# A change to a kernel

A Trainium2 kernel in raw Bass for eight cores. Each change is traced through the code before it is run; then its result is given, and at the end why.

## The inputs

From the reference program:

~~~python
kernel_name = 'mk_decoder_postln_d1_seqx_r8_da0a43'
~~~

The reference program's inputs, by name, type and shape, before any split over the cores:

~~~text
x: float32 [16, 128, 256]
ctx_2048: float32 [16, 128, 256]
L0_attn_Wq: float32 [256, 256]
L0_attn_bq: float32 [256]
L0_attn_Wk: float32 [64, 256]
L0_attn_bk: float32 [64]
L0_attn_Wv: float32 [64, 256]
L0_attn_bv: float32 [64]
L0_attn_Wo: float32 [256, 256]
L0_attn_bo: float32 [256]
L0_xattn_ln_w: float32 [256]
L0_xattn_ln_b: float32 [256]
L0_xattn_wq: float32 [2048, 256]
L0_xattn_wq_scale: float32 []
L0_xattn_q_in_scale: float32 [256]
L0_xattn_wqx: float32 [2048, 256]
L0_xattn_wqx_scale: float32 []
L0_xattn_qx_in_scale: float32 [256]
L0_xattn_wk: float32 [1024, 256]
L0_xattn_wk_scale: float32 []
L0_xattn_k_in_scale: float32 [256]
L0_xattn_wv: float32 [1024, 256]
L0_xattn_wv_scale: float32 []
L0_xattn_v_in_scale: float32 [256]
L0_xattn_w_kv_x: float32 [2048, 256]
L0_xattn_qln_w: float32 [128]
L0_xattn_qln_b: float32 [128]
L0_xattn_kln_w: float32 [128]
L0_xattn_kln_b: float32 [128]
L0_xattn_qxln_w: float32 [128]
L0_xattn_qxln_b: float32 [128]
L0_xattn_kxln_w: float32 [128]
L0_xattn_kxln_b: float32 [128]
L0_xattn_wproj: float32 [256, 4096]
L0_xattn_proj_w_scale: float32 []
L0_xattn_proj_in_scale: float32 []
L0_xattn_proj_smooth: float32 [4096]
L0_ffn_gate_w: float32 [32, 256]
L0_ffn_Wg: float32 [32, 256, 96]
L0_ffn_Wu: float32 [32, 256, 96]
L0_ffn_Wd: float32 [32, 96, 256]
L0_ffn_cWg: float32 [16, 256, 128]
L0_ffn_cWu: float32 [16, 256, 128]
L0_ffn_cWd: float32 [16, 128, 256]
~~~

## The kernel

This version passes the check below. Parts that the changes do not touch are left out, as marked.

~~~python
from contextlib import ExitStack
import concourse.bass as bass
from concourse import mybir
ALU = mybir.AluOpType
ACT = mybir.ActivationFunctionType
F32 = mybir.dt.float32
F32R = mybir.dt.float32r
BF16 = mybir.dt.bfloat16
U16 = mybir.dt.uint16
AX_X = mybir.AxisListType.X
P = 128
CORES = 8
NB = 16 // CORES
T = 128
NT = NB * T
D = 256
KC = D // P
EPS = 1e-5
HKV, G, HD = 8, 4, 8
QKV = D + 2 * HKV * HD
TERMS = 3
HALF = HKV // 2
STACK = TERMS * HALF * HD
PVW = HKV * HD + HKV
def ap_bcast(ap, axis, n):
    a = ap.unsqueeze(axis)
    shape = list(a.shape)
    shape[axis] = n
    return a.to_broadcast(shape)
# ... lines 30 to 32 left out
    def __init__(self, eng, sem, count=0):
        self.eng, self.sem, self.count = eng, sem, count
    def link(self, ins):
        ins.then_inc(self.sem, 1)
        self.count += 1
        self.eng.wait_ge(self.sem, self.count)
# ... lines 39 to 41 left out
def build(nc, a, ctx):
    def sem(name):
        return ctx.enter_context(nc.semaphore(name))
    def place(stack, side):
        return lambda name, shape, dt: stack.enter_context(nc.sbuf_tensor("sb_" + name, shape, dt, side=side))
    banks = [ctx.enter_context(nc.psum_tensor(f"bank{i}", [P, 512], F32)) for i in range(8)]
    sb = place(ctx, "left")
    xres = sb("xres", [P, NB, D], F32)
    stats = sb("stats", [P, NB, 6], F32)
    ident = sb("ident", [P, P], F32)
    norm = Norm(sb, sem)
    with ExitStack() as right:
        with ExitStack() as left:
            A = stage_a(nc, a, sem, left, banks, xres, stats, ident)
            early = early_buffers(place(right, "right"))
        L = stage_l(nc, a, sem, banks, xres, stats, ident, norm, early)
        B = stage_b(nc, a, sem, sb, banks, xres, ident, early, A.done, A.early_done)
        late = late_buffers(sb)
    C = stage_c(nc, a, sem, place(ctx, "right"), banks, xres, stats, ident, norm, late, A.done, B)
    with nc.Block() as block:
        @block.sync
        def _(sp):
            A.sync(sp)
            L.sync(sp)
            C.sync(sp)
# ... lines 67 to 77 stand in the diff
            first, second, third = L.PARTS
            end_a = A.scalar(act)
            L.divide(act, 0, first)
            L.divide(act, 0, second)
            end_a(0)
# ... lines 83 to 98 stand in the diff
        def _(dve):
            first, second, third = L.PARTS
            end_a = A.vector(dve, L.set_up, lambda dve: norm.moments(dve, stats, 0), lambda dve: L.first_norm(dve, 0))
            L.second_norm(dve, 0)
# ... lines 103 to 135 stand in the diff
        self.mv, self.rstd = sb("ln_mv", [P, NB, 2], F32), sb("ln_rstd", [P, NB], F32)
        self.veps, self.minus_half = sb("ln_veps", [P, NB], F32), sb("ln_minus_half", [P, NB], F32)
        self.var_ready, self.eps_added, self.rstd_ready, self.set_up = (sem("ln_" + n) for n in ("var_ready", "eps_added", "rstd_ready", "set_up"))
    def root(self, pool, b, n):
        if n == 0:
            pool.memset(self.minus_half[:], -0.5).then_inc(self.set_up, 1)
            pool.wait_ge(self.set_up, 1)
        pool.wait_ge(self.var_ready, n + 1)
        pool.tensor_scalar(self.veps[:, b:b + 1], self.mv[:, b, 1:2], EPS, None, ALU.add).then_inc(self.eps_added, 1)
        pool.wait_ge(self.eps_added, n + 1)
        pool.tensor_tensor(self.rstd[:, b:b + 1], self.veps[:, b:b + 1], self.minus_half[:, b:b + 1], ALU.pow).then_inc(self.rstd_ready, 1)
    def moments(self, dve, stats, b):
        dve.bn_aggr(self.mv[:, b, :], stats[:, b, :]).then_inc(self.var_ready, 1)
    def apply(self, dve, out, x, b, n):
        dve.wait_ge(self.rstd_ready, n + 1)
        return dve.tensor_scalar(out, x, self.mv[:, b, 0:1], self.rstd[:, b:b + 1], ALU.subtract, ALU.mult)
def stage_a(nc, a, sem, inner, banks, xres, stats, ident):
    def sb(name, shape, dt):
        return inner.enter_context(nc.sbuf_tensor("sb_" + name, shape, dt))
    bank_s, bank_p, bank_o, bank_y = banks[2:4], banks[4:6], banks[6], banks[7]
    bank_qkv = (banks[0], banks[6])
    HEADS = (QKV - HKV * HD) // HD
    GAP = PVW + HD
    def bank_stack(b, r):
        return (banks[1], bank_p[0], bank_p[1])[r] if b == 0 else (banks[1], banks[0], banks[1])[r]
# ... lines 161 to 163 left out
    rope, gmask = sb("rope", [P, 2, HD], F32), sb("gmask", [STACK, HALF], F32)
# ... lines 165 to 168 left out
    kbd = [sb(f"kbd{i}", [STACK, 2, HALF, P], F32R) for i in range(2)]
    v_h, v_l = ([sb(f"v_{n}{i}", [P, (HKV + 1) * PVW], F32R) for i in range(2)] for n in "hl")
    smax = [sb(f"smax{i}", [P, HALF], F32) for i in range(2)]
    probs = [sb(f"probs{i}", [P, HALF, P], F32) for i in range(4)]
# ... lines 173 to 176 left out
    x_loaded, tables_loaded, masks_loaded, rest_loaded = (sem("a_" + n) for n in ("x_loaded", "tables_loaded", "masks_loaded", "rest_loaded"))
# ... lines 178 to 182 left out
    stackT_ready, k_spread, qT_kept = sem("stackT_ready"), sem("k_spread"), sem("qT_kept")
    s_ready, max_ready, p_ready = sem("s_ready"), sem("a_max_ready"), sem("p_ready")
    pT_ready, pT_high, pT_low, pv_done = sem("pT_ready"), sem("pT_high"), sem("pT_low"), sem("pv_done")
# ... lines 186 to 191 stand in the diff
        sp.wait_ge(x_loaded, 48)
        sp.dma_start(w_o[:], a["w_oT"].rearrange("(c p) n -> p c n", p=P)).then_inc(rest_loaded, 16)
        sp.dma_start(b_o[:], a["b_o"].to_broadcast([P, D])).then_inc(rest_loaded, 16)
        sp.dma_start(xres[:], a["x"].rearrange("b t d -> t b d")).then_inc(rest_loaded, 16)
    rot_q = rot[:, 0:D].rearrange("p (j c) -> p j c", j=2 * G)
    rot_k = rot[:, D:HEADS * HD].rearrange("p (h c) -> p h c", h=2)
    def scalar(act):
        def load_tables():
# ... lines 200 to 202 left out
            act.dma_start(ident[:], a["ident"]).then_inc(masks_loaded, 16)
            act.dma_start(gmask[:], a["gmask"]).then_inc(masks_loaded, 16)
# ... lines 205 to 208 left out
        def keep_qT(b, r):
            act.wait_ge(stackT_ready, 3 * b + r + 2)
            if b >= 2:
                act.wait_ge(s_ready, 8 * (b - 1))
            act.activation(qT[b % 2][:, r * G:(r + 1) * G, :], bank_stack(b, r + 1)[0:STACK, :].rearrange("p (j t) -> p j t", j=G),
                           ACT.Copy).then_inc(qT_kept, 1)
# ... lines 215 to 221 left out
        def high(b, n):
            act.wait_ge(pT_ready, 8 * b + n + 1)
            if b >= 2:
                act.wait_ge(pv_done, HKV * (b - 2) + HALF * (n // G + 1))
            act.activation(pT_h[2 * (b % 2) + n // G][:, :, n % G, :], bank_p[n % 2][:].rearrange("p (g t) -> p g t", g=HALF),
                           ACT.Copy).then_inc(pT_high, 1)
        def keep_oT(b):
            act.wait_ge(pv_done, HKV * (b + 1))
# ... lines 230 to 232 left out
        def keep_aT(b):
# ... lines 234 to 236 left out
            act.activation(aT[:], bank_y[:, 0:D].rearrange("p (c t) -> p c t", c=KC), ACT.Copy).then_inc(aT_kept, 1)
        def first():
            load_tables()
            stack_q()
            keep_qT(0, 0)
            keep_qT(0, 1)
            exps(0, 0)
# ... lines 244 to 251 stand in the diff
                    keep_aT(b - 1)
                high(b, n)
                if n < 6:
                    exps(b, n + 2)
# ... lines 256 to 260 left out
        def end(part):
            (keep_oT, keep_aT)[part](NB - 1)
        return end
    def gpsimd(pool, meanwhile):
# ... lines 265 to 311 left out
        pool.tensor_tensor(xres[:], xres[:], ap_bcast(b_o[:], 1, NB), ALU.add).then_inc(biased, 1)
    def vector(dve, meanwhile, summed, turned_low):
        link = Chain(dve, a_dve).link
        def bias(b):
# ... lines 316 to 318 left out
            dve.tensor_tensor(qkv[b][:, D:QKV], bank_qkv[b % 2][:, D:QKV], b_qkv[:, D:QKV], ALU.add).then_inc(qkv_used, 1)
        def turn_first():
# ... lines 321 to 326 left out
            link(dve.tensor_tensor(cosd[:].rearrange("p (h d) -> p h d", d=HD), src, ap_bcast(rope[:, 0, :], 1, HEADS), ALU.mult))
            dve.tensor_tensor(rot[:], rot[:], cosd[:], ALU.add).then_inc(rotated, 1)
            dve.wait_ge(rotated, 1)
            dve.tensor_copy(k_stack[:, :, 0, :], rot_k)
            link(dve.tensor_copy(k_stack[:, :, 2, :], rot_k))
# ... lines 332 to 345 stand in the diff
                              negate=True).then_inc(max_ready, 1)
        def low(b, n):
            h = 2 * (b % 2) + n // G
            dve.wait_ge(pT_high, 8 * b + n + 1)
            dve.tensor_tensor(pT_l[h][:, :, n % G, :], bank_p[n % 2][:].rearrange("p (g t) -> p g t", g=HALF),
                              pT_h[h][:, :, n % G, :].bitcast(F32), ALU.subtract).then_inc(pT_low, 1)
        def normalise(b):
# ... lines 353 to 355 left out
            for j in range(G):
                ins = dve.tensor_tensor(attn[:, :, j, :], o3[:, j, 0:HKV * HD].rearrange("p (g d) -> p g d", g=HKV),
                                        ap_bcast(rsum[:, j, :], 2, HD), ALU.mult)
            ins.then_inc(attn_ready, 1)
        def residual(b):
# ... lines 361 to 364 left out
            dve.tensor_tensor(r, r, bank_y[:, 0:D], ALU.add).then_inc(y_used, 1)
            dve.wait_ge(y_used, b + 1)
            link(dve.bn_stats(stats[:, b, :], r))
        def first():
            dve.memset(ones[:], 1.0).then_inc(ones_set, 1)
            dve.wait_ge(bias_spread, 1)
            dve.tensor_scalar(b_qkv[:, 0:D], bank_y[:, 0:D], float(HD) ** -0.5, None, ALU.mult)
            link(dve.tensor_copy(b_qkv[:, D:QKV], bank_y[:, D:QKV]))
# ... lines 373 to 388 stand in the diff
                    maxima(b + 1, n - 6)
                if n == 6 and b >= 1:
# ... lines 391 to 407 stand in the diff
            pe.wait_ge(qkv_used, 1)
            for _ in range(times):
                pe.matmul(bank_y[:, 0:P], ident[:], ident[:], start=True, stop=True)
# ... lines 411 to 414 left out
        def project(b):
            own = slice(b * T, (b + 1) * T)
            if b >= 2:
                pe.wait_ge(qkv_used, b - 1)
            for c in range(KC):
                mm = pe.matmul(bank_qkv[b % 2][:, 0:QKV], xT[:, c, own], w_qkv[:, c, :], start=(c == 0), stop=(c == KC - 1))
            mm.then_inc(qkv_ready, 1)
        def turn_stack(b, r):
            if r == 0 and b == 0:
                pe.wait_ge(k_stacked, 1)
# ... lines 425 to 441 stand in the diff
                pe.wait_ge(p_ready, 8 * b + n - 1)
            h, j = n // G, n % G
            pe.matmul(bank_s[n % 2][:], qT[b % 2][:, h * G + j, :], kbd[b % 2][:, h].rearrange("p g k -> p (g k)"),
                      start=True, stop=True).then_inc(s_ready, 1)
        def turn_p(b, n):
            pe.wait_ge(p_ready, 8 * b + n + 1)
# ... lines 448 to 452 left out
        def weigh(b, kv):
            h = 2 * (b % 2) + kv // HALF
            if kv % HALF == 0:
                pe.wait_ge(pT_low, 8 * b + G * (kv // HALF + 1))
            if kv == 0:
                pe.wait_ge(v_ready, b + 1)
                if b == 0:
                    pe.wait_ge(qkv_used, 2)
                else:
                    pe.wait_ge(oT_kept, b)
            ph, pl = (t[h][:, kv % HALF].rearrange("p j t -> p (j t)") for t in (pT_h, pT_l))
            wh, wl = (t[b % 2][:, kv * PVW:(kv + 1) * PVW] for t in (v_h, v_l))
            pe.matmul(bank_o[0:PVW, :], wh, ph, start=(kv == 0), stop=False)
            pe.matmul(bank_o[0:PVW, :], wh, pl, start=False, stop=False)
            pe.matmul(bank_o[0:PVW, :], wl, ph, start=False, stop=(kv == HKV - 1)).then_inc(pv_done, 1)
# ... lines 468 to 487 left out
        def step(b):
            for n in range(8):
# ... lines 490 to 492 left out
                if b >= 1:
                    for kv in WEIGH_NEXT.get(n, ()):
# ... lines 495 to 510 stand in the diff
            project(b)
        pe.wait_ge(masks_loaded, 32)
        for r in range(3):
# ... lines 514 to 528 stand in the diff
            (turn_attn, out_product)[part](NB - 1)
# ... lines 530 to 536 stand in the diff
    return s
XG, XH, XD = 8, 2, 128
PAIRS = XG // 2
PH = 2 * XH
KINDS = 4
Q, K_, V_, QX = range(KINDS)
FP8_MAX = 448.0
UNITS = PAIRS * NB
# ... lines 545 to 551 left out
def early_buffers(sb):
    e = Stage()
    e.w8, e.wp = [sb("w8_0", [P, KC, W8COLS], F32R)], [sb("wp_0", [P, 2 * PH, D], BF16)]
    e.wc_raw = [sb(f"wc_raw{i}", [P, KC, CCOLS], F32) for i in range(2)]
    e.wc_h, e.wc_l = [sb("wc_h0", [P, KC, CCOLS], F32R)], [sb("wc_l0", [P, KC, CCOLS], F32R)]
    e.ctxT, e.c_h, e.c_l = sb("ctxT", [P, KC, NT], F32), sb("c_h", [P, KC, NT], F32R), sb("c_l", [P, KC, NT], F32R)
# ... lines 558 to 563 stand in the diff
    e.y_scale, e.y_bias = (sb(n, [P, KINDS, KC], F32) for n in ("y_scale", "y_bias"))
    e.w_scale, e.out_scale = sb("w_scale", [P, KINDS], F32), sb("out_scale", [P, 2], F32)
    e.smooth, e.smooth_r = sb("smooth", [P, 2, XG * XH], F32), sb("smooth_r", [P, 2, XG * XH], F32)
    e.minus_half = sb("b_minus_half", [P, PH + 2], F32)
    e.norm_w, e.norm_b = sb("norm_w", [P, 4], F32), sb("norm_b", [P, 4], F32)
    return e
def stage_l(nc, a, sem, banks, xres, stats, ident, norm, e):
    loaded, ctx_loaded, wc_loaded = sem("l_loaded"), sem("ctx_loaded"), [sem(f"wc_loaded{i}") for i in range(2)]
    wc_split = sem("wc_split")
# ... lines 573 to 582 stand in the diff
    chains = {}
    def sync(sp):
        sp.dma_start(e.ctxT[:], a["ctxT"].rearrange("(c p) t -> p c t", p=P)).then_inc(ctx_loaded, 16)
        for dst, src in constants:
            sp.dma_start(dst[:], src).then_inc(loaded, 16)
# ... lines 588 to 591 left out
    def split_context(pool):
        pool.wait_ge(ctx_loaded, 16)
        pool.tensor_copy(e.c_h[:], e.ctxT[:]).then_inc(c_high, 1)
# ... lines 595 to 615 stand in the diff
        link(norm.apply(dve, x, x, b, 2 * b))
        link(dve.bn_stats(stats[:, b, :], x))
        norm.moments(dve, stats, b)
    def second_norm(dve, b):
        norm.apply(dve, e.z[:, b, :], xres[:, b, :], b, 2 * b + 1).then_inc(z_ready, 1)
# ... lines 621 to 636 stand in the diff
        act.wait_ge(xq_ready, parts_until(b, part))
        for kind in part:
# ... lines 639 to 648 stand in the diff
    def lows(dve, b, part):
        dve.wait_ge(xq_ready, parts_until(b, part))
        for kind in part:
            dve.wait_ge(x_high, KINDS * b + kind + 1)
            for c in range(KC):
                ins = dve.scalar_tensor_tensor(out=e.x_l[:, b, kind, c, :], in0=e.xq[:, b, kind, c, :], scalar=e.fold[:, kind, c:c + 1],
                                               in1=e.x_h[:, b, kind, c, :].bitcast(F32), op0=ALU.mult, op1=ALU.subtract)
# ... lines 656 to 662 stand in the diff
def stage_b(nc, a, sem, sb, banks, xres, ident, e, a_done, a_early_done):
    HALVES = 2 * UNITS
    HEADS = PH + 2
    bank_q, bank_kv = (banks[0], banks[1]), (banks[2], banks[3])
# ... lines 667 to 670 left out
    st, mv = sb("b_st", [P, 2, HEADS, 6], F32), sb("b_mv", [P, 2, HEADS, 2], F32)
    nvar, nrstd, nmean, nbias = (sb("b_" + n, [P, 2, HEADS], F32) for n in ("nvar", "nrstd", "nmean", "nbias"))
    normed = sb("normed", [P, 2, HEADS, XD], F32)
    qT, kT = sb("qTb", [P, PH, P], F32), sb("kTb", [P, 2, P], F32)
    vv = [sb(f"vv{i}", [P, 2, XD], F32) for i in range(3)]
    negmax, psum_, precip = (sb("b_" + n, [P, 2, PH], F32) for n in ("negmax", "psum", "precip"))
    probs, pT = sb("b_probs", [P, 2, PH, P], F32), sb("b_pT", [P, 2, PH, P], F32)
# ... lines 678 to 681 left out
    f_ready, st_done, var_ready = sem("f_ready"), sem("st_done"), sem("var_ready")
    rstd_ready, b_pool = sem("rstd_ready"), sem("b_pool")
    q_normed, k_normed, v_kept = sem("q_normed"), sem("k_normed"), sem("v_kept")
    turned, q_kept, k_kept = sem("b_turned"), sem("q_kept"), sem("k_kept")
    s_ready, max_ready, exp_done, recip_ready = sem("bs_ready"), sem("max_ready"), sem("exp_done"), sem("recip_ready")
    p_ready, pT_ready, pT_kept = sem("bp_ready"), sem("bpT_ready"), sem("bpT_kept")
# ... lines 688 to 693 stand in the diff
    last_unit = lambda b: max(U for U in range(UNITS) if batch(2 * U) == b)
    def load_w8(pool, gp):
# ... lines 696 to 710 left out
    def split_low(pool, gp, c):
        pool.wait_ge(wc_high, KC * (gp - 1) + c + 1)
        pool.tensor_tensor(wc_l[gp % 2][:, c], e.wc_raw[gp % 2][:, c], wc_h[gp % 2][:, c].bitcast(F32), ALU.subtract).then_inc(e.wc_split, 1)
    def gpsimd(pool, meanwhile, load_more):
        link = Chain(pool, b_pool, 1).link
# ... lines 716 to 741 stand in the diff
                gp = loads_w8_at[H]
                pool.wait_ge(f_ready, 2 * (last_half(gp - 2) + 1))
                load_w8(pool, gp)
            if H in loads_wp_at:
# ... lines 746 to 753 stand in the diff
        for c in range(KC):
            split_high(act, gp, c)
    def split_first_pair(pool):
# ... lines 757 to 759 left out
        for c in range(KC):
            pool.wait_ge(wc_first, c + 1)
            pool.tensor_tensor(wc_l[0][:, c], e.wc_raw[0][:, c], wc_h[0][:, c].bitcast(F32), ALU.subtract).then_inc(e.wc_split, 1)
    def split_high(act, gp, c):
# ... lines 764 to 766 left out
        if gp >= 2:
            act.wait_ge(f_ready, 2 * (last_half(gp - 2) + 1))
        act.activation(wc_h[gp % 2][:, c], e.wc_raw[gp % 2][:, c], ACT.Copy).then_inc(wc_high, 1)
    def scalar(act, extra, at_end):
        def also(H, place):
            if (H, place) in extra:
                extra[H, place]()
        def norm_q(h):
            s = h % 2
            act.wait_ge(rstd_ready, h + 1)
            for i in range(PH):
# ... lines 778 to 785 stand in the diff
            act.wait_ge(turned, 2 * h + 1)
            act.activation(qT[:].rearrange("p h t -> p (h t)"), T_QP[:], ACT.Identity,
                           bias=e.norm_b[:, s:s + 1], scale=e.norm_w[:, s:s + 1]).then_inc(q_kept, 1)
            act.wait_ge(turned, 2 * h + 2)
            act.activation(kT[:].rearrange("p h t -> p (h t)"), T_KO[:, 0:2 * P], ACT.Identity,
                           bias=e.norm_b[:, 3 - s:4 - s], scale=e.norm_w[:, 3 - s:4 - s]).then_inc(k_kept, 1)
        def exps(h):
            s = h % 2
            act.wait_ge(max_ready, h + 1)
            for i in range(PH):
                ins = act.activation(probs[:, s, i, :], bank_s[s][:, i * P:(i + 1) * P], ACT.Exp,
                                     bias=negmax[:, s, i:i + 1], accum_out=psum_[:, s, i:i + 1])
            ins.then_inc(exp_done, 1)
        def keep_p(h):
# ... lines 800 to 809 stand in the diff
                at_end(act)
            if H + 1 < HALVES:
# ... lines 812 to 824 stand in the diff
                split_high(act, *highs_at[H])
            also(H, "end")
    def vector(dve, extra, at_end):
        link = Chain(dve, b_dve).link
        def also(H, place):
            if (H, place) in extra:
# ... lines 831 to 837 stand in the diff
                src = bank_q[s][:, i * XD:(i + 1) * XD] if i < PH else bank_kv[s][:, (i - PH) * XD:(i - PH + 1) * XD]
                ins = dve.bn_stats(st[:, s, i, :], src)
            ins.then_inc(st_done, 1)
            dve.wait_ge(st_done, h + 1)
            for i in range(HEADS):
                ins = dve.bn_aggr(mv[:, s, i, :], st[:, s, i, :])
            ins.then_inc(var_ready, 1)
        def norm_k(h):
            s = h % 2
            dve.wait_ge(rstd_ready, h + 1)
            for i in range(2):
                ins = dve.tensor_scalar(normed[:, s, PH + i, :], bank_kv[s][:, i * XD:(i + 1) * XD], mv[:, s, PH + i, 0:1],
                                        nrstd[:, s, PH + i:PH + i + 1], ALU.subtract, ALU.mult)
            ins.then_inc(k_normed, 1)
        def maxima(h):
            s = h % 2
            dve.wait_ge(s_ready, h + 1)
            dve.tensor_reduce(negmax[:, s], bank_s[s][:].rearrange("p (h k) -> p h k", h=PH), AX_X, ALU.max,
                              negate=True).then_inc(max_ready, 1)
        def sums(h):
            dve.wait_ge(exp_done, h + 1)
            dve.reciprocal(precip[:, h % 2], psum_[:, h % 2]).then_inc(recip_ready, 1)
        def scaled(h):
            s, gp = h % 2, pair(h)
            dve.wait_ge(o_ready, h + 1)
            dve.tensor_tensor(yb[h // 2 % 2][:, s], bank_s[s][:].rearrange("p (h t) -> p h t", h=PH),
                              ap_bcast(e.smooth_r[:, s, gp * PH:(gp + 1) * PH], 2, P), ALU.mult).then_inc(o_used, 1)
# ... lines 865 to 871 left out
        def rounding_ends(U, s=None):
            dve.tensor_tensor(flat(catq, s), flat(total, s), flat(magic, s), ALU.subtract).then_inc(cat_ready, 1)
        def add_out(U):
            dve.wait_ge(y_ready, U + 1)
            x = xres[:, batch(2 * U), :]
# ... lines 877 to 916 stand in the diff
        sums(HALVES - 2)
# ... lines 918 to 926 left out
        for s in range(2):
            if s == 1:
                at_end(dve, 0)
                scaled(HALVES - 1)
            rounding_begins(UNITS - 1, s)
            rounding_adds(UNITS - 1, s)
# ... lines 933 to 942 stand in the diff
                pe.wait_ge(q_normed, h - 1)
            pe.wait_ge(w8_loaded[gp % 2], 16 * (gp // 2 + 1))
            product(bank_q[s][:], b, gp, (Q, QX)[s], ("q", "qx")[s], PH * XD).then_inc(f_ready, 1)
        def product(out, b, gp, kind, name, width):
            pe.wait_ge(e.x_low, KINDS * b + kind + 1)
# ... lines 948 to 952 left out
        def project_kv(h):
            s, b, gp = h % 2, batch(h), pair(h)
            if h >= 2:
                pe.wait_ge(k_normed, h - 1)
                pe.wait_ge(v_kept, h - 1)
            bank = bank_kv[s]
            if s == 0:
                product(bank[:, 0:2 * XD], b, gp, K_, "k", 2 * XD)
                mm = product(bank[:, 2 * XD:4 * XD], b, gp, V_, "v", 2 * XD)
            else:
                pe.wait_ge(e.wc_split, KC * (gp + 1))
                pe.wait_ge(e.c_low, 1)
                wh, wl, own = wc_h[gp % 2], wc_l[gp % 2], slice(b * T, (b + 1) * T)
                for c in range(KC):
                    pe.matmul(bank[:], e.c_h[:, c, own], wh[:, c, :], start=(c == 0), stop=False)
                    pe.matmul(bank[:], e.c_h[:, c, own], wl[:, c, :], start=False, stop=False)
                    mm = pe.matmul(bank[:], e.c_l[:, c, own], wh[:, c, :], start=False, stop=(c == KC - 1))
            mm.then_inc(f_ready, 1)
# ... lines 971 to 977 left out
        def turn_k(h):
            pe.wait_ge(k_normed, h + 1)
# ... lines 980 to 984 left out
        def scores(h):
# ... lines 986 to 990 left out
            for i in range(PH):
# ... lines 992 to 1001 stand in the diff
            s = h % 2
            pe.wait_ge(pT_kept, h + 1)
            for g in range(2):
                mm = pe.matmul(bank_s[s][:, g * XH * P:(g + 1) * XH * P], vv[h % 3][:, g, :],
                               pT[:, s, g * XH:(g + 1) * XH, :].rearrange("p h t -> p (h t)"), start=True, stop=True)
            mm.then_inc(o_ready, 1)
        def out_product(U, halves=range(2)):
# ... lines 1009 to 1011 left out
            for s in halves:
                for i in range(PH):
                    mm = pe.matmul(T_KO[:, 0:D], catq[:, s, i, :], wp[gp % 2][:, s * PH + i, :],
# ... lines 1015 to 1046 stand in the diff
        turn_q(HALVES - 1)
        turn_k(HALVES - 1)
        pe.wait_ge(k_kept, HALVES)
# ... lines 1050 to 1062 left out
    s.load_first, s.load_rest, s.gpsimd, s.scalar, s.vector, s.tensor, s.split_pair, s.split_first_pair, s.added, s.projected, s.halves, s.last_unit = load_first, load_rest, gpsimd, scalar, vector, tensor, split_pair, split_first_pair, y_used, f_ready, HALVES, last_unit
# ... lines 1064 to 1087 left out
    part = lambda d: slice(d % 2 * NT, (d % 2 + 1) * NT)
# ... lines 1089 to 1102 left out
    normed, written, c_dve = sem("n_normed"), sem("n_written"), sem("c_dve")
    own = lambda b: slice(b * T, (b + 1) * T)
# ... lines 1105 to 1132 left out
    def gpsimd(pool):
        def split_low(t):
            k = t % SPLITS
            pool.wait_ge(w_high, t + 1)
            if t >= SPLITS:
                pool.wait_ge(tile_done, t - SPLITS + 1)
            pool.tensor_tensor(w_l[k][:], e.raw[t % RAWS][:], w_h[k][:].bitcast(F32), ALU.subtract).then_inc(w_ready, 1)
        for b in range(NB):
            norm.root(pool, b, FIRST + b)
        for t in range(AHEAD, TILES):
            split_low(t)
        for b in range(NB):
            norm.root(pool, b, FIRST + NB + b)
# ... lines 1146 to 1198 left out
        link = chains.setdefault("dve", Chain(dve, c_dve)).link
# ... lines 1200 to 1216 left out
        link = chains["dve"].link
# ... lines 1218 to 1358 left out
    s.sync, s.load_sel, s.gpsimd, s.scalar, s.vector, s.tensor = sync, load_sel, gpsimd, scalar, vector, tensor
    s.split_first, s.enter, s.end_of_b = split_first, enter, end_of_b
# ... lines 1361 to 1363 left out
    own = slice(core * NB, (core + 1) * NB)
# ... lines 1365 to 1379 left out
    get = lambda n: np.asarray(inputs[x8 + n])
# ... lines 1381 to 1433 left out
~~~

## The check

Each version is built for the chip and then run in the instruction-level simulator with its race detector on. The run must end, and the outputs must be finite and agree with the reference within bounds. A version can fail by a data race, a semaphore race, a deadlock, NaN or inf, wrong values, a read of memory that it has not written, or a refusal by the build. The simulator fills memory that was never written with NaN and refuses most reads of bytes that still belong to an earlier tile.

## Change 1, to the kernel above

~~~diff
--- before.py
+++ after.py
@@ -67,11 +67,13 @@
         @block.gpsimd
         def _(pool):
             A.gpsimd(pool, L.split_context)
+            L.set_up_more(pool)
             B.load_first(pool)
             B.split_first_pair(pool)
             B.load_rest(pool)
-            L.gpsimd(pool, 0)
-            B.gpsimd(pool, lambda pool: L.gpsimd(pool, 1), C.load_sel)
+            for i in range(2):
+                L.root(pool, 0, i)
+            B.gpsimd(pool, lambda pool, i: L.root(pool, 1, i), C.load_sel)
             C.gpsimd(pool)
         @block.scalar
         def _(act):
@@ -83,16 +85,13 @@
             L.highs(act, 0, first)
             L.highs(act, 0, second)
             L.divide(act, 0, third)
-            end_a(1)
             L.highs(act, 0, third)
-            B.split_pair(act, 1)
             B.scalar(act, {
-                (0, "exps"): lambda: L.divide(act, 1, first),
-                (0, "keep_v"): lambda: L.divide(act, 1, second),
-                (0, "keep_qk"): lambda: L.divide(act, 1, third),
-                (0, "end"): lambda: L.highs(act, 1, first),
-                (1, "keep_p"): lambda: L.highs(act, 1, second),
-                (1, "end"): lambda: L.highs(act, 1, third),
+                ("first", "norm_q"): lambda: end_a(1),
+                (0, "end"): lambda: L.affine(act, 1),
+                (2, "keep_v"): lambda: L.highs(act, 1, first),
+                (2, "exps"): lambda: L.highs(act, 1, second),
+                (2, "end"): lambda: L.highs(act, 1, third),
             }, C.split_first)
             C.scalar(act)
         @block.vector
@@ -103,33 +102,33 @@
             L.rounds(dve, 0, first)
             L.rounds(dve, 0, second)
             L.lows(dve, 0, first)
-            end_a(0)
             L.lows(dve, 0, second)
-            L.rounds(dve, 0, third)
             def behind_first_moments():
+                L.rounds(dve, 0, third)
+                end_a(0)
                 L.lows(dve, 0, third)
+            def behind_second_moments():
                 end_a(1)
                 norm.moments(dve, stats, 1)
+            def round_second_batch():
+                L.divides(dve, 1)
+                L.rounds(dve, 1, L.WHOLE)
             B.vector(dve, {
-                (0, "moments"): behind_first_moments,
-                (0, "norm_k"): lambda: L.first_norm(dve, 1),
-                (1, "moments"): lambda: L.second_norm(dve, 1),
-                (1, "norm_k"): lambda: L.rounds(dve, 1, first),
-                (0, "sums"): lambda: L.rounds(dve, 1, second),
-                (1, "maxima"): lambda: L.lows(dve, 1, first),
-                (0, "scaled"): lambda: L.lows(dve, 1, second),
-                (1, "sums"): lambda: L.rounds(dve, 1, third),
-                (2, "maxima"): lambda: L.lows(dve, 1, third),
+                ("first", "moments"): behind_first_moments,
+                ("first", "end"): behind_second_moments,
+                (0, "maxima"): lambda: L.first_norm(dve, 1),
+                (0, "end"): lambda: L.second_norm(dve, 1),
+                (1, "scaled"): lambda: L.divides(dve, 0),
+                (1, "end"): round_second_batch,
+                (2, "scaled"): lambda: L.lows(dve, 1, first),
+                (2, "sums"): lambda: L.lows(dve, 1, second),
+                (2, "end"): lambda: L.lows(dve, 1, third),
             }, lambda dve, part: C.enter(dve, 0, part))
             C.vector(dve)
         @block.tensor
         def _(pe):
             end_a = A.tensor(pe, lambda pe: L.tensor(pe, 0))
-            B.tensor(pe, {
-                (0, "project_q"): lambda: end_a(0),
-                (0, "project_kv"): lambda: end_a(1),
-                (0, "scores"): lambda: L.tensor(pe, 1),
-            }, C.end_of_b)
+            B.tensor(pe, end_a, lambda: L.tensor(pe, 1), C.end_of_b)
             C.tensor(pe)
 class Norm:
     def __init__(self, sb, sem):
@@ -186,6 +185,7 @@
     oT_kept, o_ready, attn_ready = sem("oT_kept"), sem("o_ready"), sem("attn_ready")
     aT_ready, aT_kept, y_ready, y_used = sem("aT_ready"), sem("aT_kept"), sem("y_ready"), sem("y_used")
     WEIGH_SAME, WEIGH_NEXT = {4: (0,), 5: (1,), 6: (2,), 7: (3,)}, {0: (4, 5), 1: (6, 7)}
+    STACK_NEXT = {2: 0, 3: 1, 5: 2}
     def sync(sp):
         sp.dma_start(xT[:], a["xT"].rearrange("(c p) t -> p c t", p=P)).then_inc(x_loaded, 16)
         sp.dma_start(w_qkv[:, 1, :], a["w_qkvT"][P:2 * P, :]).then_inc(x_loaded, 16)
@@ -244,8 +244,8 @@
             exps(0, 1)
         def step(b):
             for n in range(8):
-                if n in (4, 5) and b + 1 < NB:
-                    keep_qT(b + 1, n - 4)
+                if n in (4, 6) and b + 1 < NB:
+                    keep_qT(b + 1, n // 2 - 2)
                 if n == 2 and b >= 1:
                     keep_oT(b - 1)
                 if n == 5 and b >= 1:
@@ -332,14 +332,12 @@
             dve.tensor_tensor(k_stack[:, :, 1, :], rot_k, k_stack[:, :, 0, :].bitcast(F32), ALU.subtract).then_inc(k_stacked, 1)
             dve.wait_ge(stack_high, 1)
             dve.tensor_tensor(q_stack[:, :, 2, :], rot_q, q_stack[:, :, 0, :].bitcast(F32), ALU.subtract).then_inc(stacked, 1)
-        def spread_k(b):
+        def spread_k(b, h):
             dve.wait_ge(stackT_ready, 3 * b + 1)
             if b >= 2:
                 dve.wait_ge(s_ready, 8 * (b - 1))
-            for h in range(2):
-                ins = dve.tensor_tensor(kbd[b % 2][:, h], ap_bcast(bank_stack(b, 0)[0:STACK, h * P:(h + 1) * P], 1, HALF),
-                                        ap_bcast(gmask[:], 2, P), ALU.mult)
-            ins.then_inc(k_spread, 1)
+            dve.tensor_tensor(kbd[b % 2][:, h], ap_bcast(bank_stack(b, 0)[0:STACK, h * P:(h + 1) * P], 1, HALF),
+                              ap_bcast(gmask[:], 2, P), ALU.mult).then_inc(k_spread, 1)
         def maxima(b, n):
             dve.wait_ge(s_ready, 8 * b + n + 1)
             dve.tensor_reduce(smax[n % 2][:], bank_s[n % 2][:].rearrange("p (g k) -> p g k", g=HALF), AX_X, ALU.max,
@@ -373,16 +371,15 @@
             bias(0)
             dve.wait_ge(tables_loaded, 16)
             turn_first()
+            dve.wait_ge(masks_loaded, 32)
+            for h in range(2):
+                spread_k(0, h)
             for b in range(1, NB):
                 bias(b)
-            dve.wait_ge(masks_loaded, 32)
-            spread_k(0)
             maxima(0, 0)
             maxima(0, 1)
         def step(b):
             for n in range(8):
-                if n == 3 and b + 1 < NB:
-                    spread_k(b + 1)
                 if n < 6:
                     maxima(b, n + 2)
                 elif b + 1 < NB:
@@ -391,17 +388,19 @@
                     residual(b - 1)
                     summed(dve)
                 low(b, n)
+                if n in (3, 4) and b + 1 < NB:
+                    spread_k(b + 1, n - 3)
+                if n == 5 and b == 0:
+                    meanwhile(dve)
                 if n == 3 and b >= 1:
                     normalise(b - 1)
-                if n == 6 and b >= 1:
+                if n == 7 and b >= 1:
                     turned_low(dve)
         def end(part):
             (normalise, residual)[part](NB - 1)
         first()
         for b in range(NB):
             step(b)
-            if b == 0:
-                meanwhile(dve)
         return end
     def tensor(pe, meanwhile):
         def keep_busy(times):
@@ -425,17 +424,17 @@
             elif r == 0 or (r == 1 and b == 0):
                 pe.wait_ge(stacked, b + 1)
             if r == 2 and b >= 1:
-                pe.wait_ge(k_spread, b + 1)
+                pe.wait_ge(k_spread, 2 * (b + 1))
             elif b >= 1:
-                pe.wait_ge(k_spread, b)
+                pe.wait_ge(k_spread, 2 * b)
                 pe.wait_ge(qT_kept, 2 * b)
             for j in range(G if r >= 1 else 2):
                 src = q_stack[:, (r - 1) * G + j] if r >= 1 else k_stack[:, j]
                 mm = pe.transpose(bank_stack(b, r)[0:STACK, j * P:(j + 1) * P], src.rearrange("p a c -> p (a c)").bitcast(F32), ident[:])
             mm.then_inc(stackT_ready, 1)
         def scores(b, n):
-            if n == 0:
-                pe.wait_ge(k_spread, b + 1)
+            if n % G == 0:
+                pe.wait_ge(k_spread, 2 * b + n // G + 1)
             if n % G == 0:
                 pe.wait_ge(qT_kept, 2 * b + n // G + 1)
             if 8 * b + n >= 2:
@@ -495,16 +494,16 @@
                         weigh(b - 1, kv)
                 for kv in WEIGH_SAME.get(n, ()):
                     weigh(b, kv)
-                if n in (2, 3, 4) and b + 1 < NB:
-                    turn_stack(b + 1, n - 2)
                 if n == 4 and b >= 1:
                     turn_attn(b - 1)
-                if n == 5 and b >= 1:
+                if n == 6 and b >= 1:
                     out_product(b - 1)
                 if n < 5:
                     scores(b, n + 3)
                 elif b + 1 < NB:
                     scores(b + 1, n - 5)
+                if n in STACK_NEXT and b + 1 < NB:
+                    turn_stack(b + 1, STACK_NEXT[n])
         spread_bias()
         pe.wait_ge(x_loaded, 48)
         for b in range(NB):
@@ -514,15 +513,14 @@
             turn_stack(0, r)
         for n in range(3):
             if n == 2:
-                keep_busy(6)
+                keep_busy(4)
             scores(0, n)
         pe.wait_ge(zeroed, 6)
         for b in range(NB):
             step(b)
-        for n, kvs in WEIGH_NEXT.items():
-            for kv in kvs:
-                weigh(NB - 1, kv)
-            if n == 0:
+        for kv in range(HALF, HKV):
+            weigh(NB - 1, kv)
+            if kv == HKV - 2:
                 meanwhile(pe)
         turn_o(NB - 1)
         def end(part):
@@ -530,7 +528,7 @@
         return end
     s = Stage()
     def early_done(eng):
-        eng.wait_ge(k_spread, NB)
+        eng.wait_ge(k_spread, 2 * NB)
         eng.wait_ge(stackT_ready, 3 * NB)
         eng.wait_ge(y_ready, NB - 1)
     s.sync, s.scalar, s.gpsimd, s.vector, s.tensor, s.done, s.early_done = sync, scalar, gpsimd, vector, tensor, y_ready, early_done
@@ -558,6 +556,7 @@
     e.x_h, e.x_l = sb("xq_h", [P, NB, KINDS, KC, T], F32R), sb("xq_l", [P, NB, KINDS, KC, T], F32R)
     e.z = sb("z", [P, NB, D], F32)
     e.y, e.magic, e.total = (sb(n, [P, KINDS, KC, T], BF16) for n in ("l_y", "l_magic", "l_total"))
+    e.lnT = sb("lnT", [P, KC, T], F32)
     e.xq = sb("xq", [P, NB, KINDS, KC, T], BF16)
     e.ln_wb = sb("ln_wb", [P, 2, KC], F32)
     e.in_scale, e.in_recip, e.fold = (sb(n, [P, KINDS, KC], F32) for n in ("in_scale", "in_recip", "fold"))
@@ -573,10 +572,11 @@
     z_ready, zT_ready, y_divided, xq_ready, x_high, x_low = (sem("l_" + n) for n in ("z_ready", "zT_ready", "y_divided", "xq_ready", "x_high", "x_low"))
     c_high, c_low, set_up_done = sem("c_high"), sem("c_low"), sem("l_set_up")
     l_dve = sem("l_dve")
-    bank_z = (banks[1], banks[7])
-    PARTS = ((Q,), (K_, V_), (QX,))
+    z_T = (banks[1][:, 0:D], banks[5][:, D:2 * D])
+    PARTS, WHOLE = ((Q,), (K_, V_), (QX,)), (Q, K_, V_, QX)
+    ln_ready = sem("l_ln_ready")
     def parts_until(b, part):
-        return len(PARTS) * b + PARTS.index(part) + 1
+        return PARTS.index(part) + 1 if b == 0 else len(PARTS) + 1
     constants = ((e.ln_wb, a["ln_wb"]), (e.in_scale, a["in_scale"]), (e.w_scale, a["w_scale"].to_broadcast([P, KINDS])),
                  (e.smooth, a["smooth"]), (e.norm_w, a["norm_w"]), (e.norm_b, a["norm_b"]),
                  (e.out_scale, a["out_scale"].to_broadcast([P, 2])))
@@ -595,21 +595,21 @@
     def set_up(dve):
         chain = chains.setdefault("dve", Chain(dve, l_dve))
         link = chain.link
-        dve.wait_ge(c_high, 1)
-        dve.tensor_tensor(e.c_l[:], e.ctxT[:], e.c_h[:].bitcast(F32), ALU.subtract).then_inc(c_low, 1)
         dve.wait_ge(loaded, 16 * len(constants))
         link(dve.reciprocal(e.in_recip[:], e.in_scale[:]))
+        link(dve.reciprocal(e.smooth_r[:], e.smooth[:]))
         for t, w in ((e.y_scale, e.ln_wb[:, 0]), (e.y_bias, e.ln_wb[:, 1])):
-            dve.tensor_tensor(t[:], e.in_recip[:], ap_bcast(w, 1, KINDS), ALU.mult)
-        link(dve.reciprocal(e.smooth_r[:], e.smooth[:]))
-        link(dve.tensor_tensor(e.fold[:], e.in_scale[:], ap_bcast(e.w_scale[:], 2, KC), ALU.mult))
-        link(dve.tensor_tensor(e.out_scale[:, 0:1], e.out_scale[:, 0:1], e.out_scale[:, 1:2], ALU.mult))
+            dve.tensor_tensor(t[:], e.in_recip[:], ap_bcast(w, 1, KINDS), ALU.mult).then_inc(set_up_done, 1)
+    def set_up_more(pool):
+        pool.wait_ge(c_high, 1)
+        pool.tensor_tensor(e.c_l[:], e.ctxT[:], e.c_h[:].bitcast(F32), ALU.subtract).then_inc(c_low, 1)
+        pool.wait_ge(loaded, 16 * len(constants))
+        pool.tensor_tensor(e.fold[:], e.in_scale[:], ap_bcast(e.w_scale[:], 2, KC), ALU.mult).then_inc(set_up_done, 1)
+        pool.tensor_tensor(e.out_scale[:, 0:1], e.out_scale[:, 0:1], e.out_scale[:, 1:2], ALU.mult).then_inc(set_up_done, 1)
         for t in (e.norm_w, e.norm_b):
-            ins = dve.tensor_scalar(t[:, 0:2], t[:, 0:2], float(XD) ** -0.5, None, ALU.mult)
-        ins.then_inc(set_up_done, 1)
-    def gpsimd(pool, b):
-        norm.root(pool, b, 2 * b)
-        norm.root(pool, b, 2 * b + 1)
+            pool.tensor_scalar(t[:, 0:2], t[:, 0:2], float(XD) ** -0.5, None, ALU.mult).then_inc(set_up_done, 1)
+    def root(pool, b, i):
+        norm.root(pool, b, 2 * b + i)
     def first_norm(dve, b):
         link = chains["dve"].link
         x = xres[:, b, :]
@@ -621,16 +621,14 @@
     def tensor(pe, b):
         pe.wait_ge(z_ready, b + 1)
         for c in range(KC):
-            mm = pe.transpose(bank_z[b][:, c * P:(c + 1) * P], e.z[:, b, c * P:(c + 1) * P], ident[:])
+            mm = pe.transpose(z_T[b][:, c * P:(c + 1) * P], e.z[:, b, c * P:(c + 1) * P], ident[:])
         mm.then_inc(zT_ready, 1)
     def divide(act, b, part):
         act.wait_ge(zT_ready, b + 1)
-        act.wait_ge(set_up_done, 1)
-        if b >= 1:
-            act.wait_ge(xq_ready, parts_until(b - 1, part))
+        act.wait_ge(set_up_done, 6)
         for kind in part:
             for c in range(KC):
-                ins = act.activation(e.y[:, kind, c, :], bank_z[b][:, c * P:(c + 1) * P], ACT.Identity,
+                ins = act.activation(e.y[:, kind, c, :], z_T[b][:, c * P:(c + 1) * P], ACT.Identity,
                                      bias=e.y_bias[:, kind, c:c + 1], scale=e.y_scale[:, kind, c:c + 1])
         ins.then_inc(y_divided, 1)
     def highs(act, b, part):
@@ -639,10 +637,19 @@
             for c in range(KC):
                 ins = act.activation(e.x_h[:, b, kind, c, :], e.xq[:, b, kind, c, :], ACT.Copy, scale=e.fold[:, kind, c:c + 1])
             ins.then_inc(x_high, 1)
+    def affine(act, b):
+        act.wait_ge(zT_ready, b + 1)
+        for c in range(KC):
+            ins = act.activation(e.lnT[:, c, :], z_T[b][:, c * P:(c + 1) * P], ACT.Identity,
+                                 bias=e.ln_wb[:, 1, c:c + 1], scale=e.ln_wb[:, 0, c:c + 1])
+        ins.then_inc(ln_ready, 1)
+    def divides(dve, c):
+        dve.wait_ge(ln_ready, 1)
+        dve.tensor_tensor(e.y[:, :, c, :], ap_bcast(e.lnT[:, c, :], 1, KINDS), ap_bcast(e.in_recip[:, :, c], 2, T), ALU.mult).then_inc(y_divided, 1)
     def rounds(dve, b, part):
         link = chains["dve"].link
         flat = lambda t: t[:, part[0]:part[-1] + 1].rearrange("p k c t -> p (k c t)")
-        dve.wait_ge(y_divided, parts_until(b, part))
+        dve.wait_ge(y_divided, parts_until(b, part) if b == 0 else len(PARTS) + KC)
         fp8_magic(dve, link, flat(e.y[:]), flat(e.magic[:]))
         link(dve.tensor_tensor(flat(e.total[:]), flat(e.y[:]), flat(e.magic[:]), ALU.add))
         dve.tensor_tensor(flat(e.xq[:, b]), flat(e.total[:]), flat(e.magic[:]), ALU.subtract).then_inc(xq_ready, 1)
@@ -656,7 +663,9 @@
             ins.then_inc(x_low, 1)
     e.wc_loaded, e.wc_split, e.c_low, e.x_low, e.set_up_done = wc_loaded, wc_split, c_low, x_low, set_up_done
     s = Stage()
-    s.sync, s.split_context, s.set_up, s.gpsimd, s.tensor = sync, split_context, set_up, gpsimd, tensor
+    s.sync, s.split_context, s.set_up, s.root, s.tensor = sync, split_context, set_up, root, tensor
+    s.affine, s.divides, s.WHOLE = affine, divides, WHOLE
+    s.set_up_more = set_up_more
     s.divide, s.highs, s.first_norm, s.second_norm, s.rounds, s.lows = divide, highs, first_norm, second_norm, rounds, lows
     s.PARTS = PARTS
     return s
@@ -688,6 +697,7 @@
     o_ready, o_used = sem("bo_ready"), sem("bo_used")
     cat_ready, y_ready, y_used = sem("cat_ready"), sem("by_ready"), sem("by_used")
     b_dve = sem("b_dve")
+    FOLLOW = {0: (2,), 1: (3,), 2: (4,), 3: (5, 6)}
     pair = lambda h: h // (4 * NB) * 2 + h // 2 % 2
     batch = lambda h: h // 4 % NB
     last_half = lambda gp: max(h for h in range(HALVES) if pair(h) == gp)
@@ -716,26 +726,26 @@
         def roots(h):
             s = h % 2
             pool.wait_ge(var_ready, h + 1)
-            pool.tensor_scalar(nmean[:, s, 0:PH], mv[:, s, 0:PH, 0], -1.0, None, ALU.mult)
+            pool.tensor_scalar(nmean[:, s], mv[:, s, :, 0], -1.0, None, ALU.mult)
             link(pool.tensor_scalar(nvar[:, s], mv[:, s, :, 1], EPS, None, ALU.add))
             link(pool.tensor_tensor(nrstd[:, s], nvar[:, s], e.minus_half[:], ALU.pow))
-            pool.tensor_tensor(nbias[:, s, 0:PH], nmean[:, s, 0:PH], nrstd[:, s, 0:PH], ALU.mult).then_inc(rstd_ready, 1)
+            pool.tensor_tensor(nbias[:, s], nmean[:, s], nrstd[:, s], ALU.mult).then_inc(rstd_ready, 1)
         def weights(h):
             s = h % 2
             pool.wait_ge(recip_ready, h + 1)
-            pool.tensor_tensor(probs[:, s], probs[:, s], ap_bcast(precip[:, s], 2, P), ALU.mult).then_inc(p_ready, 1)
+            for g in range(2):
+                own = slice(g * XH, (g + 1) * XH)
+                pool.tensor_tensor(probs[:, s, own], probs[:, s, own], ap_bcast(precip[:, s, own], 2, P), ALU.mult).then_inc(p_ready, 1)
         pool.wait_ge(b_pool, 1)
         roots(0)
-        meanwhile(pool)
+        meanwhile(pool, 0)
+        roots(1)
         split_low(pool, 1, 0)
-        roots(1)
+        meanwhile(pool, 1)
         for H in range(HALVES):
-            if H == 1:
-                roots(3)
             weights(H)
             if H == 0:
                 split_low(pool, 1, 1)
-                roots(2)
             if H == 4:
                 load_more(pool)
             if H in loads_w8_at:
@@ -746,8 +756,9 @@
                 gp = loads_wp_at[H]
                 pool.wait_ge(y_ready, last_half(gp - 2) // 2 + 1)
                 load_wp(pool, gp)
-            if H >= 1 and H + 3 < HALVES:
-                roots(H + 3)
+            for h in FOLLOW.get(H, (H + 3,)):
+                if h < HALVES:
+                    roots(h)
             if H in lows_at:
                 split_low(pool, *lows_at[H])
     def split_pair(act, gp):
@@ -778,8 +789,15 @@
                 ins = act.activation(normed[:, s, i, :], bank_q[s][:, i * XD:(i + 1) * XD], ACT.Identity,
                                      bias=nbias[:, s, i:i + 1], scale=nrstd[:, s, i:i + 1])
             ins.then_inc(q_normed, 1)
+            if h == 0:
+                return
+            for i in range(2):
+                ins = act.activation(normed[:, s, PH + i, :], bank_kv[s][:, i * XD:(i + 1) * XD], ACT.Identity,
+                                     bias=nbias[:, s, PH + i:PH + i + 1], scale=nrstd[:, s, PH + i:PH + i + 1])
+            ins.then_inc(k_normed, 1)
         def keep_v(h):
-            act.wait_ge(k_normed, h + 1)
+            if h == 0:
+                act.wait_ge(k_normed, 1)
             act.activation(vv[h % 3][:].rearrange("p g d -> p (g d)"), bank_kv[h % 2][:, 2 * XD:4 * XD], ACT.Copy).then_inc(v_kept, 1)
         def keep_qk(h):
             s = h % 2
@@ -800,10 +818,11 @@
             act.wait_ge(pT_ready, h + 1)
             act.activation(pT[:, h % 2].rearrange("p h t -> p (h t)"), T_QP[:], ACT.Copy).then_inc(pT_kept, 1)
         norm_q(0)
+        also("first", "norm_q")
         keep_v(0)
         keep_qk(0)
+        split_pair(act, 1)
         for H in range(HALVES + 1):
-            also(H, "exps")
             if H == 0:
                 exps(0)
             if H == HALVES:
@@ -812,13 +831,12 @@
                 norm_q(H + 1)
             if H >= 1:
                 keep_p(H - 1)
-            also(H, "keep_p")
             if H + 1 < HALVES:
                 keep_v(H + 1)
             also(H, "keep_v")
             if 0 < H < HALVES:
                 exps(H)
-            also(H, "keep_qk")
+            also(H, "exps")
             if H + 1 < HALVES:
                 keep_qk(H + 1)
             if H in highs_at:
@@ -831,7 +849,7 @@
                 extra[H, place]()
         def moments(h):
             s = h % 2
-            dve.wait_ge(f_ready, 2 * h + 1)
+            dve.wait_ge(f_ready, 4 if h == 1 else 2 * h + 1)
             for i in range(HEADS):
                 if i == PH:
                     dve.wait_ge(f_ready, 2 * h + 2)
@@ -877,40 +895,31 @@
             dve.scalar_tensor_tensor(out=x, in0=T_KO[:, 0:D], scalar=e.out_scale[:, 0:1],
                                      in1=x, op0=ALU.mult, op1=ALU.add).then_inc(y_used, 1)
         moments(0)
-        also(0, "moments")
+        also("first", "moments")
         norm_k(0)
-        also(0, "norm_k")
         moments(1)
-        also(1, "moments")
+        also("first", "end")
         for H in range(HALVES - 2):
             rounds, adds = (H - 3) // 2, (H - 5) // 2
-            if H == 0:
-                maxima(0)
-            norm_k(H + 1)
-            also(H + 1, "norm_k")
-            if H >= 1:
-                maxima(H)
-                also(H, "maxima")
-            if H == 1:
-                moments(3)
+            maxima(H)
+            also(H, "maxima")
             if H % 2 == 1 and adds >= 0:
                 add_out(adds)
             if H >= 1:
                 scaled(H - 1)
-                also(H - 1, "scaled")
+            also(H, "scaled")
             if H % 2 == 0 and rounds >= 0:
                 rounding_adds(rounds)
             sums(H)
             also(H, "sums")
+            for h in FOLLOW.get(H, (H + 3,)):
+                if h < HALVES:
+                    moments(h)
+            also(H, "end")
             if H % 2 == 0 and rounds >= 0:
                 rounding_ends(rounds)
             if H % 2 == 1 and rounds >= 0:
                 rounding_begins(rounds)
-            if H == 0:
-                moments(2)
-            if H >= 1 and H + 3 < HALVES:
-                moments(H + 3)
-        norm_k(HALVES - 1)
         maxima(HALVES - 2)
         scaled(HALVES - 3)
         rounding_adds(UNITS - 3)
@@ -933,10 +942,13 @@
             rounding_ends(UNITS - 1, s)
         at_end(dve, 1)
         add_out(UNITS - 1)
-    def tensor(pe, extra, at_end):
-        def also(H, place):
-            if (H, place) in extra:
-                extra[H, place]()
+    def tensor(pe, end_a, enter_next, at_end):
+        def keep_busy(times):
+            for _ in range(times):
+                pe.matmul(bank_q[0][:, 0:P], ident[:], ident[:], start=True, stop=True)
+        def project(h):
+            project_q(h)
+            project_kv(h)
         def project_q(h):
             s, b, gp = h % 2, batch(h), pair(h)
             if h >= 2:
@@ -992,10 +1004,11 @@
                 mm = pe.matmul(bank_s[s][:, i * P:(i + 1) * P], qT[:, i, :], kT[:, i // XH, :], start=True, stop=True)
             mm.then_inc(s_ready, 1)
         def turn_p(h):
-            pe.wait_ge(p_ready, h + 1)
             if h + 1 < HALVES:
                 pe.wait_ge(q_kept, h + 2)
             for i in range(PH):
+                if i % XH == 0:
+                    pe.wait_ge(p_ready, 2 * h + i // XH + 1)
                 mm = pe.transpose(T_QP[:, i * P:(i + 1) * P], probs[:, h % 2, i, :], ident[:])
             mm.then_inc(pT_ready, 1)
         def weigh(h):
@@ -1015,32 +1028,34 @@
                                    start=(s == 0 and i == 0), stop=(s == 1 and i == PH - 1))
             if halves[-1] == 1:
                 mm.then_inc(y_ready, 1)
+        keep_busy(5)
         project_q(0)
-        also(0, "project_q")
         project_kv(0)
-        also(0, "project_kv")
+        project_kv(1)
+        end_a(0)
         project_q(1)
-        project_kv(1)
         turn_q(0)
         turn_k(0)
+        end_a(1)
         for H in range(HALVES - 2):
             scores(H)
-            also(H, "scores")
-            if H == 1:
-                project_q(3)
-                project_kv(3)
             if H % 2 == 1 and H >= 5:
                 out_product((H - 5) // 2)
             if H >= 1:
                 weigh(H - 1)
             if H == 0:
-                project_q(2)
-                project_kv(2)
+                project(2)
+                enter_next()
+            if H == 1:
+                project(3)
+            if H == 3:
+                project(5)
             turn_q(H + 1)
             turn_k(H + 1)
-            if H >= 1 and H + 3 < HALVES:
-                project_q(H + 3)
-                project_kv(H + 3)
+            if H == 2:
+                project(4)
+            if H >= 3 and H + 3 < HALVES:
+                project(H + 3)
             turn_p(H)
         scores(HALVES - 2)
         weigh(HALVES - 3)
~~~

### Trace

1. Hunks in order.
   - Main block: new placements of L and A pieces inside B; Pool gains `set_up_more` and single roots.
   - Stage A: `spread_k(b, h)` raises `k_spread` per half (waits become 2b, 2(b+1), 2b+n//G+1, 2*NB). Stack turns move to n = 2, 3, 5, `keep_qT` to n = 4, 6, `out_product` to n = 6, `first_norm` to n = 7.
   - Stage L: new `lnT`, `ln_ready`, `affine`, `divides`. `z_T[1]` moves from bank 7 to bank 5, columns 256–511. `set_up_done` reaches 6; `parts_until` changes.
   - Stage B: `FOLLOW` table; K normalisation moves to ScalarE for h >= 1; `p_ready` counts two per half; `project_kv(1)` comes before `project_q(1)`; `keep_busy` on bank 0.

2. Can stage A lock up in b = 0? PE n=2 issues `turn_stack(1,0)`, raising `stackT_ready` to 4, and n=3 issues r=1 (5). ACT `keep_qT(1,0)` at n=4 waits for 5. DVE `spread_k(1,0)` and `(1,1)` at n=3 and 4 wait for 4, after `low(0,3)` and `low(0,4)`, whose highs need only `turn_p` 3 and 4.
   PE n=5 `scores(1,0)` waits `k_spread` 3, `qT_kept` 3 and `p_ready` 7 (`exps(0,6)`, ACT n=4). Then `turn_stack(1,2)` waits `k_spread` 4, given by DVE n=4. ACT n=6 waits `stackT_ready` 6, given by PE n=5. `scores(1,4)` needs `k_spread` 4 and `qT_kept` 4. No ring of waits appears.

3. Bank 1 is rewritten by `turn_stack(1,0)` after `k_spread` 2, and by r=2 after `k_spread` 4; both halves of `spread_k` have then read it. In `first()`, `spread_k(0)` now precedes `bias(1)`; it needs `masks_loaded` and `turn_stack(0,0)`, which comes after both projects, and no printed wait ties that turn to `bias(1)`.

4. b = 1: `out_product(0)` at PE n=6 follows `turn_attn(0)` at n=4 and `keep_aT(0)` at ACT n=5; `residual(0)` at DVE n=6 waits for it. `first_norm(0)` at n=7 waits `rstd_ready` 1 from Pool. It stands behind `low(1,7)`, so the remaining `weigh` calls are not held.

5. Is `set_up_done` a semaphore race, with two engines raising it? DVE adds 2 (`y_scale`, `y_bias`), Pool adds 4 (`fold`, `out_scale`, `norm_w`, `norm_b`). The printed wait is `act.wait_ge(set_up_done, 6)`, the full total. The handle is also exported as `e.set_up_done`; any user of it is in lines left out. `fold` and `c_l` now come from Pool after `loaded` and `c_high`; `c_low` still guards `c_l`. `smooth_r` is linked on DVE before `scaled` reads it.

6. Entry to B. `f_ready` order is now q0=1, kv0=2, kv1=3, q1=4. `moments(0)` waits 1 and 2; `moments(1)` waits 4 at once, matching `4 if h == 1`. `project_kv(1)` needs `wc_split` 2 and `c_low` 1, both from Pool before its roots.
   PE `end_a(0)` needs DVE's normalise, which follows `moments(0)`. `project_q(1)` needs `lows` third, which needs ACT `highs` third, which needs `rounds` third. These DVE calls are queued in that order.

7. Next, PE `turn_k(0)` waits `k_normed` 1 from DVE `norm_k(0)`, which precedes `moments(1)`. ACT does `norm_q(0)`, then `keep_aT(1)`, before `keep_v(0)`; PE `end_a(1)` follows `turn_k(0)`, then DVE `residual(1)` and `norm.moments` raise `var_ready` to 3. Pool `root(1,0)` has n=2 and waits 3. `first_norm(1)` after `maxima(0)` waits 3 and raises `var_ready` to 4; Pool `root(1,1)` then meets 4. `second_norm(1)` raises `z_ready` to 2, after `moments(2)`, which PE `project(2)` feeds before `enter_next()`. That sequence ends.

8. `k_normed` has two producers. DVE gives count 1. ACT's first increment is in `norm_q(1)`, queued behind `keep_v(0)`, which has `act.wait_ge(k_normed, 1)`. So a wait for 1 can be met only by DVE's increment. For h >= 1, `keep_v` drops its wait: `norm_q(h)` has already waited `rstd_ready`, which implies both `f_ready` counts.

9. Bank 5. `T_KO` and `T_QP` are assigned in lines left out. The printed uses of `T_KO` stay in columns 0:256, which fits the half chosen for `z_T[1]`. If `T_KO` is bank 5: `enter_next()` writes after `scores(0)`, which needs the kept kT(0) (its waits are left out). ACT reads in `affine` after `keep_qk(1)` waited `turned` 4. PE's next `T_KO` write is `turn_k(2)`, waiting `k_normed` 3 from `norm_q(2)`, queued after `affine` on ACT, a strict FIFO queue in the Trainium skill's account of PSUM. So the bank guard holds. Bank 7's last A reader, `residual(1)`, precedes `z_ready` 2, hence `scores(1)`.

10. `divides(0)` runs at (1,"scaled"), after ACT's `affine` at (0,"end"). Its shapes are [128,4,128] on all operands. `y_divided` is 3 from ACT plus 2 from DVE, and the wait is `len(PARTS) + KC` = 5. That wait also covers the same-engine read in `rounds`, where the skill's VectorE page says DRAIN gives no safe read. `xq_ready` becomes 4, and `parts_until(1, ·)` = 4. `WHOLE` is never passed to `PARTS.index`, since the conditional takes the other arm.

11. H = 2: ACT `highs(1, first)` after `keep_v(3)` raises `x_high` to 5 for DVE `lows` first. `exps(2)` needs `maxima(2)`, already issued, and then the second highs give 7. `project(4)` at PE H=2 needs `x_low` 7, and DVE `moments(4)` comes after those lows. Third highs follow `keep_qk(3)`; PE's turns for h=3 precede `project(4)`.
   H = 3: `project(5)`, `turn_q(4)`, `project(6)`; DVE and Pool take (5, 6). Statistics slot 0 for h=6 is safe: `project_q(6)` waits `q_normed` 5 and `project_kv(6)` waits `k_normed` 5, so roots(4) and their readers are done.

12. Does moving `project(5)` from H=2 to H=3 hang Pool? A load in `loads_w8_at` for pair 2 waits `f_ready` 12. With a key of 3 or more, roots(4) are already issued and PE reaches `project(5)`. A key of 2 would block roots(4), but the table is in unprinted lines, so nothing follows from it.

13. Tail: HALVES = 16. DVE's loop stops at H=13; `moments(15)` is at H=12. ACT `norm_q(15)` at H=14 supplies `k_normed` 16 for PE's final `turn_k(15)`. Pool's halves of `weights` give `p_ready` 2h+1 and 2h+2, matching `2 * h + i // XH + 1`. `nmean` and `nbias` already have HEADS columns. `lnT` adds 1 KiB per partition; the full total cannot be formed.

14. Printed waits balance and no cycle or unguarded buffer emerged. The riskiest access is ACT's read of bank 5 in `affine`, closed by `k_normed` 3 before `turn_k(2)`. Residual doubt lies in unseen users of `set_up_done`, the load tables and the bank assignment. The forecast is a pass.

Verdict before the run: it passes the check (chance of passing: 75 in 100).

### Result

The version passed the check. It also gave the right result on a Trainium2 chip.

## Why change 1 passed

A near version failed with a data race:

~~~text
PsumBankConflict: PSUM bank conflict (core 0): Activation READ(bank2) and the earlier DVE READ(bank2) both use PSUM bank 2, partitions 0-31, and nothing orders them: the earlier instruction is DVE instruction #109 and engine Activation is only synchronized with DVE instructions through #105.
[cut]
~~~

From that version to this one:

~~~diff
--- before.py
+++ after.py
@@ -797,4 +797,6 @@
             ins.then_inc(k_normed, 1)
         def keep_v(h):
+            if h == 0:
+                act.wait_ge(k_normed, 1)
             act.activation(vv[h % 3][:].rearrange("p g d -> p (g d)"), bank_kv[h % 2][:, 2 * XD:4 * XD], ACT.Copy).then_inc(v_kept, 1)
         def keep_qk(h):
~~~

The easiest place to break is `keep_v`. The old line `act.wait_ge(k_normed, h + 1)` put ScalarE's copy of bank_kv after VectorE's `norm_k`, which reads the same bank. From half 1 on, ScalarE normalises K itself, and `rstd_ready` already puts VectorE's `moments(h)` first, so that wait can go. Half 0 differs: `norm_q` returns at `if h == 0:`, and VectorE still runs `norm_k(0)` on `bank_kv[0]`, which is `banks[2]`. `keep_v(0)` reads the same bank, and only `if h == 0: act.wait_ge(k_normed, 1)` orders the two.

The near version lacks exactly those two lines, and its message names an Activation read and an earlier DVE read of bank 2. The two lines act only on `keep_v(0)`, and `rstd_ready` already orders it after `moments(0)`, so the pair is `keep_v(0)` and `norm_k(0)`, likely its second `tensor_scalar`. After `normalise`, two `lows` and two `norm_k` instructions run up to and including that one, which fits #105 to #109 if ACT's last link to VectorE is `keep_aT` behind `normalise`; that wait is not printed.

The Trainium skill's PSUM page states the rule: two engines must not access one bank and quadrant together, two reads included. The message applies the same rule. The passing version ran correctly on the chip; the near version on a chip: not run.

The trace in hindsight. Step 8 came nearest the deciding place: it cites `act.wait_ge(k_normed, 1)`, but only to rule out a semaphore race between two producers. It never says that the same line keeps `keep_v(0)` off bank 2 while `norm_k(0)` reads it. Its reason for h >= 1, through `rstd_ready`, is sound. Step 14 names bank 5 as the riskiest access, while the near version's failure was on bank 2. Steps 9 and 12 rest on left-out lines (the `T_KO` assignment and the load tables), and step 5 left the users of `e.set_up_done` open. The pass settles those doubts for the simulator, and the correct chip result shows no harm there.

To carry over. When work on a PSUM bank moves from VectorE to ScalarE for all trips but one, check that the remaining trip keeps the wait that orders the two engines' accesses to that bank, even where both only read.
